# A change to a kernel

A Trainium2 kernel in raw Bass. Each change is traced through the code before it is run; then its result is given, and at the end why.

## The inputs

From the reference program:

~~~python
kernel_name = 'mk_gnn_ffn_d1_gnn_r8_880d69'
~~~

The reference program's inputs, by name, type and shape:

~~~text
x: float32 [1250, 512]
src: int32 [20000]
dst: int32 [20000]
L0_gnn_W1: float32 [512, 512]
L0_gnn_b1: float32 [512]
L0_gnn_W2: float32 [512, 512]
L0_gnn_b2: float32 [512]
L0_ffn_router_w: float32 [8, 512]
L0_ffn_router_b: float32 [8]
L0_ffn_fc1_w: float32 [8, 2048, 512]
L0_ffn_fc1_b: float32 [8, 2048]
L0_ffn_fc2_w: float32 [8, 512, 1024]
L0_ffn_fc2_b: float32 [8, 512]
~~~

## The kernel

This version passes the check below. Parts that the changes do not touch are left out, as marked.

~~~python
from contextlib import ExitStack
import concourse.bass as bass
from concourse import mybir
F32 = mybir.dt.float32
F32R = mybir.dt.float32r
BF16 = mybir.dt.bfloat16
FP16 = mybir.dt.float16
I32 = mybir.dt.int32
ALU = mybir.AluOpType
ACT = mybir.ActivationFunctionType
AX = mybir.AxisListType
P = 128
N = 1250
D = 512
EDGES = 20000
# ... lines 16 to 23 stand in the diff
HID = 1024
CH = 6
ACT_CHUNKS = (1, 3, 2, 4, 5)
CW = KD * D
MAXT = (TOP * N + (P - 1) * EX + EX) // P
MINT = -(-TOP * N // P)
EPS = 1e-5
NO_NODE = 4095
def build(nc, x, src, dst, W1, b1, W2, b2, rw, rb, wall, fc1b, fc2b, out):
    rows_dram = nc.dram_tensor("expert_rows", (( MAXT + 1) * P, D), F32).ap()
    y_dram = nc.dram_tensor("expert_out", ((MAXT + 1) * P, D), F32).ap()
    with ExitStack() as ctx:
        def sb(name, shape, dt, c=ctx):
            return c.enter_context(nc.sbuf_tensor(name, shape, dt))
        def sem(name):
            return ctx.enter_context(nc.semaphore(name))
# ... lines 40 to 52 stand in the diff
def graph_block(nc, outer, env):
    x, src, dst, W1, b1, W2, b2, rw, rb, wall, fc2b = (env[k] for k in (
        "x", "src", "dst", "W1", "b1", "W2", "b2", "rw", "rb", "wall", "fc2b"))
    ident, xres, raw, wts, slots, yslots, gstart, ps = (env[k] for k in (
        "ident", "xres", "raw", "wts", "slots", "yslots", "gstart", "ps"))
    raw_in, scattered, rows_dram, y_dram = env["raw_in"], env["scattered"], env["rows_dram"], env["y_dram"]
    with ExitStack() as ctx:
        def sb(name, shape, dt):
# ... lines 61 to 86 stand in the diff
        stat = sb("stat", [P, 6], F32)
        mv = sb("mv", [P, NT, 2], F32)
        sd = sb("sd", [P, NT], F32)
        rs = sb("rs", [P, NT], F32)
        deg = sb("deg", [P, NT], F32)
        dis = sb("dis", [P, NT], F32)
        t4 = sb("t4", [P, 4, NT], F32)
        ones_b = sb("ones_b", [P, P], BF16)
# ... lines 95 to 100 left out
        top = sb("top", [P, TOP, NT, EX], F32)
        mx = sb("mx", [P, 6, NT], F32)
        mem_b = sb("mem_b", [P, NT, EX], BF16)
        rank = sb("rank", [P, NT, EX], F32)
        e8 = sb("e8", [P, 6, EX], F32)
# ... lines 106 to 113 stand in the diff
        w2_in = sem("w2_in")
        consts_in = sem("consts_in")
        fc2b_in = sem("fc2b_in")
        zero_out = sem("zero_out")
        pool_made = sem("pool_made")
        flags_made = sem("flags_made")
        flags_summed = sem("flags_summed")
        ranges_made = sem("ranges_made")
        dve = sem("dve")
        var_made = sem("var_made")
        root_made = sem("root_made")
        xn_made = sem("xn_made")
        xnT_ps = sem("xnT_ps")
# ... lines 127 to 132 stand in the diff
        counts_out = sem("counts_out")
        ct_ps = sem("ct_ps")
        ct_made = sem("ct_made")
# ... lines 136 to 142 stand in the diff
        agg2_ps = sem("agg2_ps")
        agg2_out = sem("agg2_out")
        lg_ps = sem("lg_ps")
        mem_made = sem("mem_made")
        rank_ps = sem("rank_ps")
# ... lines 148 to 152 left out
        GROUPS = [(0, 512), (512, 1024), (1024, NP)]
        bank = lambda i: ps[:, i, :]
        flat = ps[:, :, :].rearrange("p b n -> p (b n)")
        block = ctx.enter_context(nc.Block())
        @block.sync
        def _(sp):
            sp.dma_start(dst_i[:, :], dst).then_inc(edges_in, 16)
            sp.dma_start(src_i[:, :], src).then_inc(edges_in, 16)
            xt = x[0:(NT - 1) * P, :].rearrange("(t p) d -> p t d", p=P)
            for i in range(3):
                sp.dma_start(xres[:, 3 * i:3 * i + 3, :], xt[:, 3 * i:3 * i + 3, :]).then_inc(x_in[i], 16)
            sp.dma_start(Wg[:, :, :], W1.rearrange("(k p) n -> p k n", p=P)).then_inc(w1_in, 16)
            sp.wait_ge(pool_made, 1)
            sp.dma_start(xres[0:TAIL, NT - 1, :], x[(NT - 1) * P:N, :]).then_inc(x_in[3], 16)
            sp.dma_start(b1c[:, :], b1).then_inc(consts_in, 16)
# ... lines 168 to 175 stand in the diff
                sp.dma_start(rows_dram[g * P:(g + 1) * P, :], zeros).then_inc(zero_out, 16)
            for g in range(MINT + 1, MAXT + 1):
# ... lines 178 to 185 stand in the diff
            def step(ins):
                nonlocal made
                made += 1
                ins.then_inc(pool_made, 1)
                pool.wait_ge(pool_made, made)
            step(pool.memset(xres[:, NT - 1, :], 0.0))
            step(pool.memset(eyez[:, :], 0.0))
            mid = eyez[:, NP - P:NP]
            step(pool.affine_select(out=mid, in_=mid, compare_op=ALU.not_equal, fill=1.0, base=0,
                                    pattern=[[-1, P]], channel_multiplier=1))
            step(pool.memset(ident[:, :], 0.0))
# ... lines 197 to 208 stand in the diff
                                    base=0, pattern=[[1, P]], channel_multiplier=-1))
            step(pool.memset(valid[:, :], 1.0))
            step(pool.affine_select(out=valid[:, :], in_=valid[:, :], compare_op=ALU.is_gt, fill=0.0,
                                    base=N, pattern=[[-P, NT]], channel_multiplier=-1))
            step(pool.iota(iota_e[:, :, :], pattern=[[0, NT], [1, EX]], base=-EX, channel_multiplier=0,
                           allow_small_or_imprecise_dtypes=True))
            step(pool.iota(thr[:, :, :], pattern=[[0, EX], [P, NT]], base=0, channel_multiplier=0,
                           allow_small_or_imprecise_dtypes=True))
            pool.wait_ge(zero_out, 16 * (2 * MAXT + 1 - MINT))
            pool.wait_ge(slots_made, 1)
            for t in range(NT):
                n = P if t < NT - 1 else TAIL
                for k in range(TOP):
                    pool.indirect_dma_start(
                        rows_dram, bass.IndirectOffsetOnAxis(slots[0:n, k, t:t + 1], 0),
                        xn1[0:n, t, :], None).then_inc(scattered, 16)
            pool.wait_ge(scattered, 16 * NT * TOP)
        @block.tensor
        def _(pe):
            pe.wait_ge(flags_made, 1)
            pe.wait_ge(pool_made, 6)
            for a in range(0, NT * ET, 512):
# ... lines 231 to 236 stand in the diff
                return tr
            for t in range(NT + 1):
                if t < NT:
                    pe.wait_ge(xn_made, t + 1)
                    if t >= 2:
                        pe.wait_ge(xnT_made, t - 1)
                    transposes(t, xn[:, t % 2, :], bank(6 + t % 2)).then_inc(xnT_ps, 1)
                if t >= 1:
# ... lines 245 to 247 left out
                    pe.wait_ge(xnT_made, s + 1)
                    if s >= 2:
                        pe.wait_ge(h_made, s - 1)
                    for k in range(KD):
                        mm = pe.matmul(bank(4 + s % 2), xnT[:, s % 2, k, :], Wg[:, k, :],
                                       start=(k == 0), stop=(k == KD - 1))
                    mm.then_inc(h_ps, 1)
# ... lines 255 to 262 stand in the diff
                    n = 3 * b + q
                    if n >= 2:
                        pe.wait_ge(ct_made, n - 1)
                    for k in range(4 * q, min(4 * q + 4, NT)):
                        tr = pe.transpose(bank(6 + n % 2)[:, (k % 4) * P:(k % 4 + 1) * P],
                                          Cs[:, k * P:(k + 1) * P], ident[:, :])
                    tr.then_inc(ct_ps, 1)
            for b in range(NT):
                o = flat[:, 1536 * (b % 2):1536 * (b % 2) + NP + 1]
                if b == 1:
                    pe.wait_ge(h_made, NT)
                if b >= 2:
                    pe.wait_ge(counts_out, b - 1)
                at = NP - P - b * P
# ... lines 277 to 345 stand in the diff
            for s in range(1, NT):
                mm = pe.matmul(bank(2)[:, s * EX:NT * EX], ones_b[:, :], mem[:, 0:(NT - s) * EX],
                               start=False, stop=(s == NT - 1), skip_group_check=True)
            for t in range(NT):
                mm = pe.matmul(bank(5)[:, 0:EX], ones_b[:, :], mem_b[:, t, :], start=(t == 0),
                               stop=(t == NT - 1))
            mm.then_inc(rank_ps, 1)
            pe.wait_ge(fc2b_in, 16)
            for t in range(NT):
# ... lines 355 to 359 left out
                if t >= 2:
                    pe.wait_ge(agg2_out, NT + t - 1)
                pe.matmul(bank(3 + t % 2), cwT[:, t, :], fc2b_sb, start=True, stop=True).then_inc(eb_ps, 1)
        @block.scalar
        def _(act):
# ... lines 365 to 368 left out
            for t in range(NT + 1):
# ... lines 370 to 372 left out
                if t < NT:
                    act.wait_ge(xnT_ps, t + 1)
                    if t >= 2:
                        act.wait_ge(h_ps, t - 1)
                    act.activation(xnT[:, t % 2, :, :].rearrange("p k n -> p (k n)"), bank(6 + t % 2),
                                   ACT.Copy).then_inc(xnT_made, 1)
                if t >= 1:
                    act.wait_ge(h_ps, t)
                    act.activation(h[:, t - 1, :], bank(4 + (t - 1) % 2), ACT.Copy).then_inc(h_made, 1)
            def ct_block(b):
                for q in range(3):
                    n = 3 * b + q
                    m = min(4, NT - 4 * q)
                    act.wait_ge(ct_ps, n + 1)
                    act.activation(CT[:, 4 * q:4 * q + m, b * P:(b + 1) * P],
                                   bank(6 + n % 2)[:, 0:m * P].rearrange("p (k n) -> p k n", k=m),
                                   ACT.Copy).then_inc(ct_made, 1)
            for b in range(NT):
                act.wait_ge(counts_ps, b + 1)
                if b >= 1:
                    ct_needed = 3 * b
                    act.wait_ge(ct_ps, ct_needed)
                act.activation(deg[:, b:b + 1], flat[:, 1536 * (b % 2) + NP:1536 * (b % 2) + NP + 1], ACT.Copy)
                act.activation(Cs[:, :], flat[:, 1536 * (b % 2):1536 * (b % 2) + NP], ACT.Copy)\
# ... lines 397 to 402 stand in the diff
            n = 0
            for lo, hi in GROUPS:
                for j in range(KD):
                    act.wait_ge(agg1_scaled, n + 1)
                    act.activation(h1T[:, j, lo:hi], h1T[:, j, lo:hi], ACT.Relu, bias=b1c[:, j:j + 1])\
                       .then_inc(h1T_made, 1)
                    n += 1
# ... lines 410 to 417 stand in the diff
                if m >= 2:
                    act.wait_ge(lg_ps, m - 1)
                act.activation(xnT[:, m % 2, :, :].rearrange("p k n -> p (k n)"), bank(6 + m % 2),
                               ACT.Copy).then_inc(xnT_made, 1)
            act.wait_ge(var_made, 6 + NT)
            act.activation(mx[:, 3, :], mx[:, 2, :], ACT.Exp).then_inc(root_made, 1)
            for t in range(NT):
                act.wait_ge(cwT_ps, t + 1)
                act.activation(cwT[:, t, :], bank(6 + t % 2)[0:EX, 0:P], ACT.Copy).then_inc(cwT_made, 1)
        @block.vector
        def _(v):
            done = 0
            def link(ins):
                nonlocal done
                done += 1
# ... lines 433 to 443 stand in the diff
                link(v.tensor_tensor(a, y, y, ALU.mult))
                link(v.tensor_tensor(b, a, var, ALU.mult))
                link(v.tensor_scalar(a, b, -0.5, 1.5, ALU.mult, ALU.add))
                link(v.tensor_tensor(y, y, a, ALU.mult))
            def stats(t):
                link(v.bn_stats(stat[:, :], xres[:, t, :]))
                link(v.bn_aggr(mv[:, t, :], stat[:, :]))
            for g in range(4):
                a, b = 3 * g, min(3 * g + 3, NT)
                v.wait_ge(x_in[g], 16)
                if g == 3:
                    v.wait_ge(pool_made, 1)
                for t in range(a, b):
                    stats(t)
                v.tensor_scalar(mv[:, a:b, 1], mv[:, a:b, 1], EPS, None, ALU.add).then_inc(var_made, 1)
                v.wait_ge(root_made, g + 1)
                rsqrt(rs[:, a:b], sd[:, a:b], mv[:, a:b, 1], t4[:, 0, a:b], t4[:, 1, a:b])
                for t in range(a, b):
                    if t >= 2:
# ... lines 463 to 517 stand in the diff
                    v.wait_ge(agg1_ps, n + 1)
# ... lines 519 to 524 stand in the diff
            link(f)
            v.wait_ge(h_ps, 2 * NT)
            for m in range(NT):
                v.wait_ge(agg2_ps, m + 1)
                f = v.scalar_tensor_tensor(xres[:, m, :], bank(3 + m % 2), dis[:, m:m + 1], xres[:, m, :],
                                           ALU.mult, ALU.add)
                f.then_inc(agg2_out, 1)
                v.wait_ge(agg2_out, m + 1)
                stats(m)
                v.tensor_scalar(mv[:, m, 1:2], mv[:, m, 1:2], EPS, None, ALU.add).then_inc(var_made, 1)
                v.wait_ge(var_made, 6 + m)
                v.wait_ge(root_made, 6 + m)
                rsqrt(rs[:, m:m + 1], sd[:, m:m + 1], mv[:, m, 1:2], t4[:, 0, m:m + 1], t4[:, 1, m:m + 1])
# ... lines 538 to 544 stand in the diff
            for k in range(TOP):
                link(v.tensor_reduce(mx[:, k, :], lg[:, :, :], AX.X, ALU.max))
                link(v.tensor_tensor(sc8[:, 0, :, :], lg[:, :, :], bc(mx[:, k, :]), ALU.is_equal))
                link(v.tensor_tensor(sc8[:, 1, :, :], sc8[:, 0, :, :], iota_e[:, :, :], ALU.mult))
                link(v.tensor_reduce(mx[:, 4, :], sc8[:, 1, :, :], AX.X, ALU.min))
                link(v.tensor_tensor(top[:, k, :, :], iota_e[:, :, :], bc(mx[:, 4, :]), ALU.is_equal))
                if k == 0:
                    link(v.scalar_tensor_tensor(lg[:, :, :], top[:, 0, :, :], -3.0e38, lg[:, :, :],
                                                ALU.mult, ALU.add))
            v.tensor_tensor(mx[:, 2, :], mx[:, 1, :], mx[:, 0, :], ALU.subtract).then_inc(var_made, 1)
            link(v.tensor_tensor(sc8[:, 0, :, :], top[:, 0, :, :], top[:, 1, :, :], ALU.add))
            v.tensor_tensor(mem_b[:, :, :], sc8[:, 0, :, :], bc(valid[:, :]), ALU.mult).then_inc(mem_made, 1)
            v.wait_ge(var_made, 6 + NT)
            v.wait_ge(root_made, 6 + NT)
            link(v.tensor_scalar(mx[:, 4, :], mx[:, 3, :], 1.0, None, ALU.add))
            link(v.reciprocal(wts[:, 0, :], mx[:, 4, :]))
            link(v.tensor_tensor(wts[:, 1, :], wts[:, 0, :], mx[:, 3, :], ALU.mult))
# ... lines 562 to 577 left out
            for k in range(TOP):
                link(v.tensor_tensor(sc8[:, 0, :, :], top[:, k, :, :], rank[:, :, :], ALU.mult))
                link(v.tensor_reduce(mx[:, 4, :], sc8[:, 0, :, :], AX.X, ALU.add))
                link(v.tensor_scalar(slots[:, k, :], mx[:, 4, :], 0.0, None, ALU.add))
                link(v.tensor_scalar(yslots[:, k, :], mx[:, 4, :], float(P), None, ALU.add))
            v.sem_inc(slots_made, 1)
            link(v.tensor_tensor(sc8[:, 0, :, :], top[:, 0, :, :], bc(wts[:, 0, :]), ALU.mult))
            link(v.tensor_tensor(sc8[:, 1, :, :], top[:, 1, :, :], bc(wts[:, 1, :]), ALU.mult))
            v.tensor_tensor(sc8[:, 0, :, :], sc8[:, 0, :, :], sc8[:, 1, :, :], ALU.add).then_inc(cw_made, 1)
            for t in range(NT):
                v.wait_ge(eb_ps, t + 1)
                v.tensor_tensor(xres[:, t, :], xres[:, t, :], bank(3 + t % 2), ALU.add).then_inc(agg2_out, 1)
def expert_block(nc, outer, env):
    wall, fc1b, out = env["wall"], env["fc1b"], env["out"]
    ident, xres, raw, wts, yslots, gstart, ps = (env[k] for k in (
        "ident", "xres", "raw", "wts", "yslots", "gstart", "ps"))
    raw_in, rows_dram, y_dram = env["raw_in"], env["rows_dram"], env["y_dram"]
    with ExitStack() as ctx:
        def sb(name, shape, dt):
# ... lines 597 to 602 stand in the diff
        xg = sb("xg", [P, D], F32)
        xhi = sb("xhi", [P, KD, P], F32R)
        xlo = sb("xlo", [P, KD, P], F32R)
        t1 = sb("t1", [P, 2, D], F32)
        sl = sb("sl", [P, 2, D], F32)
        a = sb("a", [P, 2, D], F32)
        ahi = sb("ahi", [P, 2, KD, P], F32R)
        alo = sb("alo", [P, 2, KD, P], F32R)
        ysb = sb("ysb", [P, D], F32)
# ... lines 612 to 637 left out
        bank = lambda i: ps[:, i, :]
# ... lines 639 to 643 left out
        def hi_ready(eng, e, c):
            if c == 0:
                eng.wait_ge(hi_dve, e + 1)
            else:
                eng.wait_ge(hi_act, (CH - 1) * e + ACT_CHUNKS.index(c) + 1)
# ... lines 649 to 653 left out
        def tiles(eng, e):
            first = eng.value_load(gstart[0:1, bass.ds(e, 1)], min_val=0, max_val=MAXT - 1)
            last = eng.value_load(gstart[0:1, bass.ds(e + 1, 1)], min_val=1, max_val=MAXT)
# ... lines 657 to 659 left out
        def _(sp):
# ... lines 661 to 665 left out
            with sp.Fori(0, EX - 1) as e:
                for c in range(CH):
                    hi_ready(sp, e, c)
                    sp.sem_inc(tick, 1)
                    lo_ready(sp, e, c)
                    sp.sem_inc(tick, 1)
                    sp.dma_start(raw[:, c, :], wall[bass.ds(e * CH + CH + c, 1), :, :]
                                 .rearrange("a p n -> (a p) n")).then_inc(raw_in[c], 16)
                sp.wait_ge(bias_free, e + 1)
                load_bias(e + 1)
            for t in range(NT):
                n = P if t < NT - 1 else TAIL
                sp.wait_ge(summed, TOP * (t + 1))
                sp.dma_start(out[t * P:t * P + n, :], xres[0:n, t, :]).then_inc(out_stored, 16)
            sp.wait_ge(out_stored, 16 * NT)
        @block.gpsimd
        def _(pool):
# ... lines 683 to 689 left out
            pool.sem_inc(tick, 1)
            for t in range(NT):
                n = P if t < NT - 1 else TAIL
                for k in range(TOP):
                    pool.indirect_dma_start(
                        yg[0:n, t, k, :], None, y_dram,
                        bass.IndirectOffsetOnAxis(yslots[0:n, k, t:t + 1], 0)).then_inc(got[t], 16)
        @block.tensor
        def _(pe):
            def transposes(to, of):
                for k in range(KD):
                    tr = pe.transpose(to[:, k * P:(k + 1) * P], of[:, k * P:(k + 1) * P], ident[:, :])
                return tr
# ... lines 703 to 705 left out
            pe.sem_inc(fc1_ps, 1)
            def product(o, hi, lo, c, e=None, part=(0, 3 * KD), start=True, stop=True):
                steps = [(k, l, w) for l, w in ((hi, whi), (lo, whi), (hi, wlo)) for k in range(KD)]
                for n in range(*part):
# ... lines 710 to 714 left out
                    mm = pe.matmul(o, l[:, k, :], w[:, c, k, :], start=start and n == 0,
                                   stop=stop and n == len(steps) - 1)
                return mm
            with pe.Fori(0, EX) as e:
                first, last = tiles(pe, e)
                with pe.Fori(first, last) as g:
# ... lines 721 to 726 left out
                    product(bank(0), xhi, xlo, 0, e, (KD, 3 * KD)).then_inc(fc1_ps, 1)
# ... lines 728 to 731 left out
                    product(bank(3), xhi, xlo, 3, e, (KD, 3 * KD)).then_inc(fc1_ps, 1)
# ... lines 733 to 746 left out
        def _(act):
# ... lines 748 to 750 left out
            def store_y(g):
                act.wait_ge(y_ps, g + 1)
                act.activation(ysb[:, :], bank(Y), ACT.Copy).then_inc(y_out, 1)
# ... lines 754 to 763 left out
            with act.Fori(0, EX) as e:
                for c in ACT_CHUNKS:
                    if c == 4:
                        first, last = tiles(act, e)
                        act.wait_ge(y_ps, first + 1)
                    act.wait_ge(raw_in[c], 16 * e + 16)
                    act.activation(chunk(whi, c), raw[:, c, :], ACT.Copy).then_inc(hi_act, 1)
                with act.Fori(first, last) as g:
# ... lines 772 to 782 left out
                    act.sem_inc(tick, 1)
# ... lines 784 to 786 left out
            act.sem_inc(tick, 1)
        @block.vector
        def _(v):
            def lower_x(n):
                v.wait_ge(xhi_made, n)
                v.tensor_tensor(xlo[:, :, :].rearrange("p k n -> p (k n)"), bank(XT),
                                xhi[:, :, :].rearrange("p k n -> p (k n)"), ALU.subtract).then_inc(xlo_made, 1)
            lower_x(1)
            with v.Fori(0, EX) as e:
                v.wait_ge(raw_in[0], 16 * e + 16)
                v.tensor_copy(chunk(whi, 0), raw[:, 0, :]).then_inc(hi_dve, 1)
                for c in range(3):
# ... lines 799 to 801 left out
                    v.tensor_tensor(chunk(wlo, c), raw[:, c, :], chunk(whi, c), ALU.subtract).then_inc(lo_dve, 1)
                first, last = tiles(v, e)
                with v.Fori(first, last) as g:
                    def gate(q):
                        v.wait_ge(fc1_ps, 4 * g + 2 * q + 2)
                        v.tensor_tensor(t1[:, q, :], bank(2 * q), bias[:, q, 0, :], ALU.add).then_inc(t1_made, 1)
                    def up(q):
# ... lines 809 to 813 left out
                        v.tensor_tensor(a[:, q, :], a[:, q, :], sl[:, q, :], ALU.mult).then_inc(a_made, 1)
# ... lines 815 to 826 left out
                v.sem_inc(bias_free, 1)
# ... lines 828 to 868 left out
~~~

## The check

Each version is built for the chip and then run in the instruction-level simulator with its race detector on. The run must end, and the outputs must be finite and agree with the reference within bounds. A version can fail by a data race, a semaphore race, a deadlock, NaN or inf, wrong values, a read of memory that it has not written, or a refusal by the build. The simulator fills memory that was never written with NaN and refuses most reads of bytes that still belong to an earlier tile.

## Change 1, to the kernel above

~~~diff
--- before.py
+++ after.py
@@ -16,8 +16,9 @@
 NT = -(-N // P)
 NP = NT * P
 TAIL = N - (NT - 1) * P
-ET = 2 * -(-EDGES // (2 * P))
-EP = ET // 2
+EG = 4
+GE = -(-EDGES // (EG * P))
+ET = EG * GE
 KD = D // P
 EX = 8
 TOP = 2
@@ -40,13 +41,13 @@
         ps = ctx.enter_context(nc.psum_tensor("ps", [P, 8, 512], F32))
         ident = sb("ident", [P, P], F32)
         xres = sb("xres", [P, NT, D], F32)
-        raw = sb("raw", [P, CH, CW], F32)
         wts = sb("wts", [P, TOP, NT], F32)
         slots = sb("slots", [P, TOP, NT], I32)
         yslots = sb("yslots", [P, TOP, NT], I32)
         gstart = sb("gstart", [1, EX + 1], I32)
+        with nc.sbuf_tensor("raw", [P, CH, CW], F32) as raw:
+            pass
         raw_in = [sem(f"raw_in{c}") for c in range(CH)]
-        router_done = sem("router_done")
         scattered = sem("scattered")
         graph_block(nc, ctx, locals())
         expert_block(nc, ctx, locals())
@@ -61,26 +62,40 @@
             return ctx.enter_context(nc.sbuf_tensor(name, shape, dt))
         def sem(name):
             return ctx.enter_context(nc.semaphore(name))
-        CT = sb("CT", [P, NT, NP], F32)
+        with (nc.sbuf_tensor("hot_d", [P, ET, P], BF16) as hot_d,
+              nc.sbuf_tensor("flags", [P, NT * ET], BF16) as flags):
+            pass
+        with (nc.sbuf_tensor("hhi", [P, NT, D], F32R) as hhi,
+              nc.sbuf_tensor("hlo", [P, NT, D], F32R) as hlo,
+              nc.sbuf_tensor("dis_bc", [P, NP], F32) as dis_bc):
+            pass
+        sb("raw_place", [P, CH, CW], F32)
+        Cs = sb("Cs", [P, NP], F32)
+        with nc.sbuf_tensor("CT", [P, NT, NP], F32) as CT:
+            pass
+        CTr = sb("CTr", [P, NT, NP], F32R)
         h = sb("h", [P, NT, D], F32)
+        with (nc.sbuf_tensor("hot_s", [P, EG, NP], BF16) as hot_s,
+              nc.sbuf_tensor("eyez", [P, 2 * NP], BF16) as eyez,
+              nc.sbuf_tensor("iota", [P, NP], FP16) as iota,
+              nc.sbuf_tensor("src_i", [P, ET], I32) as src_i,
+              nc.sbuf_tensor("dst_i", [P, ET], I32) as dst_i):
+            pass
+        with nc.sbuf_tensor("ranges_row", [1, 2 * NP], F32) as spare:
+            pass
         h1T = sb("h1T", [P, KD, NP], F32)
         xn1 = h1T[:, :, :].rearrange("p a b -> p (a b)").rearrange("p (t d) -> p t d", t=NT)
-        flags = h1T[:, :, :].rearrange("p a b -> p (a b)")[:, 0:NT * ET // 2].bitcast(BF16)
-        spare = h1T[:, :, :].rearrange("p a b -> p (a b)")[:, NT * ET // 2:]
         Wg = sb("Wg", [P, KD, D], F32)
-        Cs = sb("Cs", [P, NP], F32)
-        hot_s = sb("hot_s", [P, 2, NP + 4], BF16)
-        hot_d = sb("hot_d", [P, 2, P], BF16)
-        eyez = sb("eyez", [P, 2 * NP], BF16)
-        iota = sb("iota", [P, NP], FP16)
         xn = sb("xn", [P, 2, D], F32)
         xnT = sb("xnT", [P, 2, KD, P], F32)
-        dis_bc = sb("dis_bc", [P, NP], F32)
         b2_bc = sb("b2_bc", [P, D], F32)
-        src_i = sb("src_i", [P, ET], I32)
-        dst_i = sb("dst_i", [P, ET], I32)
         src_f = sb("src_f", [P, ET], F32)
-        dst_f = sb("dst_f", [P, ET], F32)
+        dst_f = sb("dst_f", [P, ET], FP16)
+        blk_f = sb("blk_f", [P, ET], F32)
+        src_m = sb("src_m", [P, ET], F32)
+        many = sb("many", [P, 1], F32)
+        many_b = sb("many_b", [P, 1], BF16)
+        many_i = sb("many_i", [1, 1], I32)
         b1c = sb("b1c", [P, KD], F32)
         rwT = sb("rwT", [P, KD, EX], F32)
         rb_bc = sb("rb_bc", [P, EX], F32)
@@ -106,8 +121,9 @@
         thr = sb("thr", [P, EX, NT], F32)
         cmp8 = sb("cmp8", [P, EX, NT], F32)
         rng_i = sb("rng_i", [1, 2, NT], I32)
-        cwT = Cs[0:EX, :].rearrange("p (t n) -> p t n", t=NT)
-        fc2b_sb = dis_bc[0:EX, 0:D]
+        h_flat = h[:, :, :].rearrange("p t d -> p (t d)")
+        cwT = h_flat[0:EX, 0:NP].rearrange("p (t n) -> p t n", t=NT)
+        fc2b_sb = h_flat[0:EX, NP:NP + D]
         edges_in = sem("edges_in")
         x_in = [sem(f"x_in{i}") for i in range(4)]
         w1_in = sem("w1_in")
@@ -127,6 +143,7 @@
         xnT_made = sem("xnT_made")
         h_ps = sem("h_ps")
         h_made = sem("h_made")
+        hot_d_made = sem("hot_d_made")
         hot_made = sem("hot_made")
         hot_free = sem("hot_free")
         counts_ps = sem("counts_ps")
@@ -136,7 +153,11 @@
         diag_made = sem("diag_made")
         disbc_ps = sem("disbc_ps")
         disbc_made = sem("disbc_made")
-        h_scaled = sem("h_scaled")
+        dis_made = sem("dis_made")
+        many_summed = sem("many_summed")
+        many_found = sem("many_found")
+        hhi_made = sem("hhi_made")
+        hlo_made = sem("hlo_made")
         agg1_ps = sem("agg1_ps")
         agg1_scaled = sem("agg1_scaled")
         h1T_made = sem("h1T_made")
@@ -168,8 +189,6 @@
             sp.dma_start(rwT[:, :, :], rw.rearrange("(k p) e -> p k e", p=P)).then_inc(consts_in, 16)
             sp.dma_start(rb_bc[:, :], rb.partition_broadcast(P)).then_inc(consts_in, 16)
             sp.dma_start(b2_bc[:, :], b2.partition_broadcast(P)).then_inc(consts_in, 16)
-            for c in range(CH):
-                sp.dma_start(raw[:, c, :], wall[c, :, :]).then_inc(raw_in[c], 16)
             sp.wait_ge(pool_made, 3)
             zeros = eyez[:, 0:2 * D].bitcast(F32)
             for g in range(MAXT + 1):
@@ -178,8 +197,12 @@
                 sp.dma_start(y_dram[g * P:(g + 1) * P, :], zeros).then_inc(zero_out, 16)
             sp.wait_ge(h_ps, NT)
             sp.dma_start(Wg[:, :, :], W2.rearrange("(k p) n -> p k n", p=P)).then_inc(w2_in, 16)
-            sp.wait_ge(agg1_scaled, 3 * KD)
+            sp.wait_ge(hhi_made, NT)
+            sp.wait_ge(hlo_made, NT)
             sp.dma_start(fc2b_sb, fc2b).then_inc(fc2b_in, 16)
+            sp.wait_ge(agg2_ps, NT)
+            for c in range(CH):
+                sp.dma_start(raw[:, c, :], wall[c, :, :]).then_inc(raw_in[c], 16)
         @block.gpsimd
         def _(pool):
             made = 0
@@ -197,12 +220,11 @@
             step(pool.affine_select(out=ident[:, :], in_=ident[:, :], compare_op=ALU.not_equal, fill=1.0,
                                     base=0, pattern=[[-1, P]], channel_multiplier=1))
             step(pool.memset(ones_b[:, :], 1.0))
-            step(pool.iota(iota[:, :], pattern=[[1, NP]], base=0, channel_multiplier=0,
+            step(pool.iota(iota[:, :], pattern=[[1, NP]], base=1, channel_multiplier=0,
                            allow_small_or_imprecise_dtypes=True))
-            step(pool.memset(hot_s[:, :, :], 1.0))
-            step(pool.iota(spare[0:1, 0:ET], pattern=[[1, EP], [0, 2]], base=1, channel_multiplier=0,
+            step(pool.iota(spare[0:1, 0:GE], pattern=[[1, GE]], base=1, channel_multiplier=0,
                            allow_small_or_imprecise_dtypes=True))
-            step(pool.iota(spare[0:1, ET:2 * ET], pattern=[[-1, EP], [0, 2]], base=EP, channel_multiplier=0,
+            step(pool.iota(spare[0:1, GE:2 * GE], pattern=[[-1, GE]], base=GE, channel_multiplier=0,
                            allow_small_or_imprecise_dtypes=True))
             step(pool.memset(ones_f[:, :], 1.0))
             step(pool.affine_select(out=below[:, :], in_=ones_b[:, :], compare_op=ALU.is_gt, fill=0.0,
@@ -231,6 +253,11 @@
                 b = min(a + 512, NT * ET)
                 mm = pe.matmul(flat[0:1, a:b], ones_b[:, 0:1], flags[:, a:b], start=True, stop=True)
             mm.then_inc(flags_summed, 1)
+            def either(large, products):
+                with pe.If(large != 0):
+                    products(CT, lambda part: part.bitcast(F32))
+                with pe.Else():
+                    products(CTr, lambda part: part)
             def transposes(t, of, to):
                 for k in range(KD):
                     tr = pe.transpose(to[:, k * P:(k + 1) * P], of[:, k * P:(k + 1) * P], ident[:, :])
@@ -255,8 +282,8 @@
             n_hot = pe.alloc_register("pe_hot")
             pe.reg_mov(n_hot, 0)
             pe.wait_ge(ranges_made, 1)
-            pe.wait_ge(pool_made, 8)
-            pe.sem_inc(hot_free, 2)
+            pe.wait_ge(hot_d_made, 1)
+            pe.sem_inc(hot_free, EG)
             def ct_block(b):
                 pe.wait_ge(counts_out, b + 1)
                 for q in range(3):
@@ -277,69 +304,86 @@
                 for lo, hi in ((0, 512), (512, 1024), (1024, NP + 1)):
                     pe.matmul(o[:, lo:hi], eyez[:, NP - P:NP], eyez[:, at + lo:at + hi],
                               start=True, stop=False, skip_group_check=True)
-                first = pe.value_load(rng_i[0:1, 0, b:b + 1], min_val=0, max_val=EP - 1)
-                last = pe.value_load(rng_i[0:1, 1, b:b + 1], min_val=1, max_val=EP)
-                with pe.Fori(first, last):
-                    for j in range(2):
+                first = pe.value_load(rng_i[0:1, 0, b:b + 1], min_val=0, max_val=GE - 1)
+                last = pe.value_load(rng_i[0:1, 1, b:b + 1], min_val=1, max_val=GE)
+                with pe.Fori(first, last) as i:
+                    for j in range(EG):
                         pe.reg_add(n_hot, n_hot, 1)
                         pe.wait_ge(hot_made, n_hot)
-                        for lo, hi in ((0, 512), (512, 1024), (1024, NP + 1)):
-                            mm = pe.matmul(o[:, lo:hi], hot_d[:, j, :], hot_s[:, j, lo:hi],
-                                           start=False, stop=False, skip_group_check=True)
-                        mm.then_inc(hot_free, 1)
+                        to_tile = hot_d[:, bass.ds(EG * i + j, 1), :].rearrange("p a n -> p (a n)")
+                        source = hot_s[:, j, :]
+                        for lo, hi in GROUPS:
+                            pe.matmul(o[:, lo:hi], to_tile, source[:, lo:hi],
+                                      start=False, stop=False, skip_group_check=True)
+                        pe.matmul(o[:, NP:NP + 1], to_tile, flags[:, bass.ds(EG * i + (b * ET + j), 1)],
+                                  start=False, stop=False, skip_group_check=True).then_inc(hot_free, 1)
                 pe.matmul(o[:, 0:1], eyez[:, NP - P:NP], eyez[:, 0:1], start=False, stop=True,
                           skip_group_check=True).then_inc(counts_ps, 1)
                 if b >= 1:
                     ct_block(b - 1)
             ct_block(NT - 1)
-            pe.wait_ge(pool_made, 11)
+            pe.wait_ge(dis_made, 1)
+            pe.matmul(bank(5)[0:1, 0:1], many_b[:, :], ones_b[:, 0:1], start=True, stop=True)\
+              .then_inc(many_summed, 1)
+            pe.wait_ge(pool_made, 10)
             for t in range(NT):
                 pe.wait_ge(diag_made, t + 1)
                 mm = pe.matmul(flat[:, t * P:(t + 1) * P], ones_f[:, :], xn[:, t % 2, 0:P],
                                start=(t % 4 == 0), stop=True, skip_group_check=True)
                 mm.then_inc(disbc_ps, 1)
-            n = 0
-            pe.wait_ge(h_scaled, NT)
             pe.wait_ge(ct_made, 3 * NT)
-            for lo, hi in GROUPS:
-                for j in range(KD):
-                    if n >= 2:
-                        pe.wait_ge(agg1_scaled, n - 1)
-                    for k in range(NT):
-                        mm = pe.matmul(bank(3 + n % 2)[:, 0:hi - lo], h[:, k, j * P:(j + 1) * P],
-                                       CT[:, k, lo:hi], start=(k == 0), stop=(k == NT - 1))
-                    mm.then_inc(agg1_ps, 1)
-                    n += 1
+            pe.wait_ge(many_found, 1)
+            large = pe.value_load(many_i[0:1, 0:1], min_val=0, max_val=1)
+            def aggregate1(counts, view):
+                n = 0
+                for lo, hi in GROUPS:
+                    for j in range(KD):
+                        if n >= 2:
+                            pe.wait_ge(agg1_scaled, n - 1)
+                        for i in range(2 * NT):
+                            k, part = i % NT, (hhi, hlo)[i // NT]
+                            if n == 0:
+                                pe.wait_ge((hhi_made, hlo_made)[i // NT], k + 1)
+                            mm = pe.matmul(bank(3 + n % 2)[:, 0:hi - lo], view(part[:, k, j * P:(j + 1) * P]),
+                                           counts[:, k, lo:hi], start=(i == 0), stop=(i == 2 * NT - 1))
+                        mm.then_inc(agg1_ps, 1)
+                        n += 1
+            either(large, aggregate1)
             pe.wait_ge(w2_in, 16)
             for m in range(NT):
                 pe.wait_ge(h1T_made, KD * (m // 4 + 1))
                 if m >= 2:
-                    pe.wait_ge(h_made, NT + m - 1)
+                    pe.wait_ge(hhi_made, NT + m - 1)
+                    pe.wait_ge(hlo_made, NT + m - 1)
                 for k in range(KD):
                     mm = pe.matmul(bank(5 + m % 2), h1T[:, k, m * P:(m + 1) * P], Wg[:, k, :],
                                    start=(k == 0), stop=(k == KD - 1))
                 mm.then_inc(h_ps, 1)
-            pe.wait_ge(h_made, 2 * NT)
             pe.wait_ge(disbc_made, 1)
-            for m in range(NT + 3):
-                if m < NT:
+            def aggregate2(counts, view):
+                for m in range(NT + 2):
+                    if m < NT:
+                        if m >= 2:
+                            pe.wait_ge(agg2_out, m - 1)
+                        for i in range(2 * NT):
+                            k, part = i % NT, (hhi, hlo)[i // NT]
+                            if m == 0:
+                                pe.wait_ge((hhi_made, hlo_made)[i // NT], NT + k + 1)
+                            mm = pe.matmul(bank(3 + m % 2), counts[:, k, m * P:(m + 1) * P],
+                                           view(part[:, k, :]), start=(i == 0), stop=(i == 2 * NT - 1))
+                        mm.then_inc(agg2_ps, 1)
+                    if 1 <= m <= NT:
+                        s = m - 1
+                        pe.wait_ge(xn_made, NT + s + 1)
+                        transposes(s, xn1[:, s, :], bank(6 + s % 2)).then_inc(xnT_ps, 1)
                     if m >= 2:
-                        pe.wait_ge(agg2_out, m - 1)
-                    for k in range(NT):
-                        mm = pe.matmul(bank(3 + m % 2), CT[:, k, m * P:(m + 1) * P], h[:, k, :],
-                                       start=(k == 0), stop=(k == NT - 1))
-                    mm.then_inc(agg2_ps, 1)
-                if 1 <= m <= NT:
-                    s = m - 1
-                    pe.wait_ge(xn_made, NT + s + 1)
-                    transposes(s, xn1[:, s, :], bank(6 + s % 2)).then_inc(xnT_ps, 1)
-                if 2 <= m <= NT + 1:
-                    s = m - 2
-                    pe.wait_ge(xnT_made, NT + s + 1)
-                    for k in range(KD):
-                        mm = pe.matmul(bank(1)[:, s * EX:(s + 1) * EX], xnT[:, s % 2, k, :], rwT[:, k, :],
-                                       start=(k == 0 and s == 0), stop=(k == KD - 1), skip_group_check=True)
-                    mm.then_inc(lg_ps, 1)
+                        s = m - 2
+                        pe.wait_ge(xnT_made, NT + s + 1)
+                        for k in range(KD):
+                            mm = pe.matmul(bank(1)[:, s * EX:(s + 1) * EX], xnT[:, s % 2, k, :], rwT[:, k, :],
+                                           start=(k == 0 and s == 0), stop=(k == KD - 1), skip_group_check=True)
+                        mm.then_inc(lg_ps, 1)
+            either(large, aggregate2)
             pe.wait_ge(mem_made, 1)
             mem = mem_b[:, :, :].rearrange("p t e -> p (t e)")
             pe.matmul(bank(2)[:, 0:NT * EX], below[:, :], mem, start=True, stop=False, skip_group_check=True)
@@ -397,6 +441,9 @@
                    .then_inc(counts_out, 1)
                 ct_block(b)
             root(5, sd[:, :], t4[:, 3, :])
+            act.wait_ge(dis_made, 1)
+            for t in range(NT):
+                act.activation(hhi[:, t, :], h[:, t, :], ACT.Copy, scale=dis[:, t:t + 1]).then_inc(hhi_made, 1)
             act.wait_ge(disbc_ps, NT)
             act.activation(dis_bc[:, :], flat[:, 0:NP], ACT.Copy).then_inc(disbc_made, 1)
             act.wait_ge(consts_in, 64)
@@ -410,8 +457,9 @@
             for m in range(NT):
                 act.wait_ge(h_ps, NT + m + 1)
                 if m == 0:
-                    act.wait_ge(agg1_ps, 12)
-                act.activation(h[:, m, :], bank(5 + m % 2), ACT.Copy, scale=dis[:, m:m + 1]).then_inc(h_made, 1)
+                    act.wait_ge(agg1_ps, 3 * KD)
+                act.activation(hhi[:, m, :], bank(5 + m % 2), ACT.Copy, scale=dis[:, m:m + 1])\
+                   .then_inc(hhi_made, 1)
             for m in range(NT):
                 root(6 + m, sd[:, m:m + 1], mv[:, m, 1:2])
                 act.wait_ge(xnT_ps, NT + m + 1)
@@ -433,11 +481,13 @@
                 ins.then_inc(dve, 1)
                 v.wait_ge(dve, done)
             v.wait_ge(edges_in, 32)
-            link(v.tensor_scalar(src_f[:, :], src_i[:, :], 0.0, None, ALU.add))
-            link(v.tensor_scalar(dst_f[:, :], dst_i[:, :], 0.0, None, ALU.add))
-            link(v.tensor_scalar(dst_i[:, :], dst_i[:, :], 7, None, ALU.arith_shift_right))
+            link(v.tensor_scalar(src_f[:, :], src_i[:, :], 1.0, None, ALU.add))
+            link(v.tensor_scalar(src_i[:, :], dst_i[:, :], P - 1, None, ALU.bitwise_and))
+            v.tensor_scalar(dst_f[:, :], src_i[:, :], 1.0, None, ALU.add)
+            link(v.tensor_scalar(dst_i[:, :], dst_i[:, :], P.bit_length() - 1, None, ALU.arith_shift_right))
+            link(v.tensor_scalar(blk_f[:, :], dst_i[:, :], 0.0, None, ALU.add))
             for b in range(NT):
-                f = v.tensor_scalar(flags[:, b * ET:(b + 1) * ET], dst_i[:, :], float(b), None, ALU.is_equal)
+                f = v.tensor_scalar(flags[:, b * ET:(b + 1) * ET], blk_f[:, :], float(b), None, ALU.is_equal)
             f.then_inc(flags_made, 1)
             def rsqrt(y, s, var, a, b):
                 link(v.reciprocal(y, s))
@@ -463,55 +513,66 @@
                         v.wait_ge(xnT_ps, t - 1)
                     v.tensor_scalar(xn[:, t % 2, :], xres[:, t, :], mv[:, t, 0:1], rs[:, t:t + 1],
                                     ALU.subtract, ALU.mult).then_inc(xn_made, 1)
-                if g == 0:
-                    v.wait_ge(flags_summed, 1)
-                    v.wait_ge(pool_made, 10)
-                    r = spare[0:1, 2 * ET:2 * ET + NT * ET]
-                    r3 = r.rearrange("p (b t) -> p b t", b=NT)
-                    link(v.tensor_scalar(r, flat[0:1, 0:NT * ET], 1.0, None, ALU.min))
-                    r2 = spare[0:1, 2 * ET + NT * ET:2 * ET + 2 * NT * ET]
-                    r23 = r2.rearrange("p (b t) -> p b t", b=NT)
-                    lim = spare[0:1, 2 * ET + 2 * NT * ET:2 * ET + 2 * NT * ET + 4 * NT]
-                    up = spare[0:1, 0:ET].unsqueeze(1).to_broadcast([1, NT, ET])
-                    down = spare[0:1, ET:2 * ET].unsqueeze(1).to_broadcast([1, NT, ET])
-                    link(v.tensor_tensor(r23, r3, up, ALU.mult))
-                    link(v.tensor_reduce(lim[:, 0:NT], r23, AX.X, ALU.max))
-                    link(v.tensor_tensor(r23, r3, down, ALU.mult))
-                    link(v.tensor_reduce(lim[:, NT:2 * NT], r23, AX.X, ALU.max))
-                    link(v.tensor_scalar(lim[:, 0:NT], lim[:, 0:NT], 1.0, None, ALU.max))
-                    link(v.tensor_scalar(lim[:, NT:2 * NT], lim[:, NT:2 * NT], -1.0, float(EP), ALU.mult, ALU.add))
-                    link(v.tensor_scalar(lim[:, 2 * NT:3 * NT], lim[:, 0:NT], -1.0, None, ALU.add))
-                    link(v.tensor_tensor(rng_i[0:1, 0, :], lim[:, NT:2 * NT], lim[:, 2 * NT:3 * NT], ALU.min))
-                    v.tensor_scalar(rng_i[0:1, 1, :], lim[:, 0:NT], 0.0, None, ALU.add).then_inc(ranges_made, 1)
-                    v.wait_ge(ranges_made, 1)
-            v.wait_ge(pool_made, 8)
+            v.wait_ge(flags_summed, 1)
+            v.wait_ge(pool_made, 9)
+            at = 2 * GE
+            row = spare[0:1, at:at + NT * GE]
+            row2 = spare[0:1, at + NT * GE:at + 2 * NT * GE]
+            lim = spare[0:1, at + 2 * NT * GE:at + 2 * NT * GE + 3 * NT].rearrange("p (q b) -> p q b", b=NT)
+            by_tile = lambda a: a.rearrange("p (b i) -> p b i", b=NT)
+            weight = lambda q: spare[0:1, q * GE:(q + 1) * GE].unsqueeze(1).to_broadcast([1, NT, GE])
+            link(v.tensor_reduce(row, flat[0:1, 0:NT * ET].rearrange("p (a j) -> p a j", j=EG), AX.X, ALU.max))
+            link(v.tensor_scalar(row, row, 1.0, None, ALU.min))
+            for q in range(2):
+                link(v.tensor_tensor(by_tile(row2), by_tile(row), weight(q), ALU.mult))
+                link(v.tensor_reduce(lim[:, q, :], by_tile(row2), AX.X, ALU.max))
+            link(v.tensor_scalar(lim[:, 0, :], lim[:, 0, :], 1.0, None, ALU.max))
+            link(v.tensor_scalar(lim[:, 1, :], lim[:, 1, :], -1.0, float(GE), ALU.mult, ALU.add))
+            link(v.tensor_scalar(lim[:, 2, :], lim[:, 0, :], -1.0, None, ALU.add))
+            link(v.tensor_tensor(lim[:, 1, :], lim[:, 1, :], lim[:, 2, :], ALU.min))
+            v.tensor_scalar(rng_i[0:1, 0, :], lim[:, 1, :], 0.0, None, ALU.add)
+            v.tensor_scalar(rng_i[0:1, 1, :], lim[:, 0, :], 0.0, None, ALU.add).then_inc(ranges_made, 1)
+            v.wait_ge(ranges_made, 1)
+            v.tensor_tensor(hot_d[:, :, :], iota[:, 0:P].unsqueeze(1).to_broadcast([P, ET, P]),
+                            dst_f[:, :].unsqueeze(2).to_broadcast([P, ET, P]), ALU.is_equal)\
+             .then_inc(hot_d_made, 1)
             n_hot = v.alloc_register("v_hot")
             v.reg_mov(n_hot, 0)
             for b in range(NT):
-                first = v.value_load(rng_i[0:1, 0, b:b + 1], min_val=0, max_val=EP - 1)
-                last = v.value_load(rng_i[0:1, 1, b:b + 1], min_val=1, max_val=EP)
+                if b >= 1:
+                    v.wait_ge(hot_made, n_hot)
+                link(v.scalar_tensor_tensor(src_m[:, :], blk_f[:, :], float(b), src_f[:, :],
+                                            ALU.is_equal, ALU.mult))
+                first = v.value_load(rng_i[0:1, 0, b:b + 1], min_val=0, max_val=GE - 1)
+                last = v.value_load(rng_i[0:1, 1, b:b + 1], min_val=1, max_val=GE)
                 with v.Fori(first, last) as i:
-                    for j in range(2):
+                    for j in range(EG):
                         v.reg_add(n_hot, n_hot, 1)
                         v.wait_ge(hot_free, n_hot)
-                        v.tensor_scalar(hot_s[:, j, 0:NP], iota[:, :], src_f[:, bass.ds(2 * i + j, 1)], None,
-                                        ALU.is_equal)
-                        v.tensor_scalar(hot_d[:, j, :], iota[:, b * P:(b + 1) * P],
-                                        dst_f[:, bass.ds(2 * i + j, 1)], None, ALU.is_equal).then_inc(hot_made, 1)
+                        v.tensor_scalar(hot_s[:, j, :], iota[:, :],
+                                        src_m[:, bass.ds(EG * i + j, 1)], None, ALU.is_equal)\
+                         .then_inc(hot_made, 1)
             v.wait_ge(counts_out, NT)
             v.tensor_scalar(t4[:, 3, :], deg[:, :], 1.0, None, ALU.add).then_inc(var_made, 1)
             v.wait_ge(var_made, 5)
             v.wait_ge(root_made, 5)
             rsqrt(dis[:, :], sd[:, :], t4[:, 3, :], t4[:, 0, :], t4[:, 1, :])
+            link(v.tensor_reduce(many[:, :], deg[:, :], AX.X, ALU.max))
+            v.tensor_scalar(many_b[:, :], many[:, :], 4000.0, None, ALU.is_gt).then_inc(dis_made, 1)
             for t in range(NT):
                 if t >= 2:
                     v.wait_ge(disbc_ps, t - 1)
                 v.tensor_scalar(xn[:, t % 2, 0:P], ident[:, :], dis[:, t:t + 1], None, ALU.mult)\
                  .then_inc(diag_made, 1)
+            v.wait_ge(many_summed, 1)
+            v.tensor_scalar(many_i[0:1, :], bank(5)[0:1, 0:1], 1.0, None, ALU.min).then_inc(many_found, 1)
             v.wait_ge(h_made, NT)
             for t in range(NT):
-                v.tensor_scalar(h[:, t, :], h[:, t, :], dis[:, t:t + 1], None, ALU.mult).then_inc(h_scaled, 1)
+                v.wait_ge(hhi_made, t + 1)
+                v.scalar_tensor_tensor(hlo[:, t, :], h[:, t, :], dis[:, t:t + 1], hhi[:, t, :],
+                                       ALU.mult, ALU.subtract).then_inc(hlo_made, 1)
             v.wait_ge(disbc_made, 1)
+            v.wait_ge(zero_out, 16 * (2 * MAXT + 1 - MINT))
             n = 0
             for lo, hi in GROUPS:
                 for j in range(KD):
@@ -519,6 +580,11 @@
                     v.tensor_tensor(h1T[:, j, lo:hi], bank(3 + n % 2)[:, 0:hi - lo], dis_bc[:, lo:hi], ALU.mult)\
                      .then_inc(agg1_scaled, 1)
                     n += 1
+            for m in range(NT):
+                v.wait_ge(h_ps, NT + m + 1)
+                v.wait_ge(hhi_made, NT + m + 1)
+                v.scalar_tensor_tensor(hlo[:, m, :], bank(5 + m % 2), dis[:, m:m + 1], hhi[:, m, :],
+                                       ALU.mult, ALU.subtract).then_inc(hlo_made, 1)
             v.wait_ge(consts_in, 64)
             for t in range(NT):
                 f = v.tensor_tensor(xres[:, t, :], xres[:, t, :], b2_bc[:, :], ALU.add)
@@ -538,7 +604,7 @@
                 v.tensor_scalar(xn1[:, m, :], xres[:, m, :], mv[:, m, 0:1], rs[:, m:m + 1],
                                 ALU.subtract, ALU.mult).then_inc(xn_made, 1)
             v.wait_ge(lg_ps, NT)
-            v.wait_ge(pool_made, 16)
+            v.wait_ge(pool_made, 15)
             bc = lambda a: a.unsqueeze(2).to_broadcast([P, NT, EX])
             link(v.tensor_tensor(lg[:, :, :], bank(1)[:, 0:NT * EX].rearrange("p (t e) -> p t e", t=NT),
                                  rb_bc[:, :].unsqueeze(1).to_broadcast([P, NT, EX]), ALU.add))
@@ -597,6 +663,7 @@
             return ctx.enter_context(nc.sbuf_tensor(name, shape, dt))
         def sem(name):
             return ctx.enter_context(nc.semaphore(name))
+        sb("raw_place2", [P, CH, CW], F32)
         whi = sb("whi", [P, CH, KD, D], F32R)
         wlo = sb("wlo", [P, CH, KD, D], F32R)
         bias = sb("bias", [P, 2, 2, D], F32)
~~~

### Trace

1. Hunks in order.
   - Constants: EG=4, GE=ceil(20000/512)=40, ET=160.
   - Outer block: `raw` is allocated and released at an address R. `router_done` goes.
   - Graph allocation: released groups (`hot_d`, `flags`), (`hhi`, `hlo`, `dis_bc`), `CT`, (`hot_s`, `eyez`, `iota`, `src_i`, `dst_i`) and `spare`, each covered by a later tensor.
   - `cwT` and `fc2b_sb` move into `h`.
   - New semaphores: `hot_d_made`, `dis_made`, `many_summed`, `many_found`, `hhi_made`, `hlo_made`.
   - sync: the `raw` loads move to the end.
   - gpsimd: one memset is removed and the iota bases change.
   - tensor: `either`, groups of four, the `many` sum, split aggregations.
   - scalar: `hhi` is written twice.
   - vector: edge decoding, ranges, `hot_d`, `src_m`, `many`, `hlo`.
   - Expert block: `raw_place2`.

2. Addresses, taking released bytes as reused by the next allocation.
   - At R: `hot_d` 160*128*2=40960 plus `flags` 1600*2=3200 gives 44160. `hhi`+`hlo`+`dis_bc` = 20480+20480+5120 = 46080. `raw_place` = 6*2048*4 = 49152. All fit.
   - Under `h1T` (20480): `hot_s` 10240, `eyez` 5120, `iota` 2560, two edge arrays of 640, total 19200. `spare` is 10240, exactly over `hot_s`.
   - The graph block loses separate buffers, so it does not grow. The expert block swaps `raw` for `raw_place2`.

3. Pool count: xres 1, eyez 2, mid 3, ident 4 and 5, ones_b 6, iota 7, two spare rows 8 and 9, ones_f 10, below 11, valid 12 and 13, iota_e 14, thr 15. The waits 9, 10 and 15 match. The PE wait for 6 covers `eyez` and `ones_b`.

4. Edge arithmetic. `src_f` is src+1. `dst_f` is (dst&127)+1, at most 128, exact in FP16. `iota` runs 1..1280, also exact. Does padding count? If the hidden preparation pads with NO_NODE=4095, its block is 31, so every flag is 0 and `src_m` is 0, which equals no entry of `iota`. The unlinked `dst_f` write is followed by linked VectorE work and the `ranges_made` wait before `hot_d` reads it.

5. Ranges. `flat[0:1, 0:1600]` covers banks 0 to 3. Folding by 4 gives 400 values, 40 per tile. `spare` uses 80+400+400+30=910 of 2560. The read now follows all four statistics groups. Can PE overwrite banks 0 to 3 meanwhile? Its intervening work targets banks 4 to 7, and the count matmuls follow `pe.wait_ge(ranges_made, 1)`. `hot_s` then overwrites `spare` after that same wait on VectorE.

6. Hot loop. PE seeds `hot_free` with 4. Trip 1, j=0: VectorE waits for 1, writes slot 0, `hot_made` 1; PE waits for 1 and frees to 5. Slot 0 is rewritten at n_hot=5, which requires that fifth increment. A middle trip keeps the lead of four. For b>=1, `v.wait_ge(hot_made, n_hot)` precedes the `src_m` rewrite. Last group: 4*39+3=159, inside 160. The flags index for b=9 is 1440+159=1599. The degree column lands at 1280, in the seeded range.

7. `many`. PE writes bank 5 after `dis_made`, so after the degree and count reads (`counts_out` 10). VectorE reads it after `many_summed`. PE next uses banks 0 to 2, then waits for `many_found` before banks 3 and 4; bank 5 is rewritten later still. No collision.

8. First `hhi`/`hlo`. ACT writes `hhi` after `dis_made`, which follows all counts, so `hot_d` is dead. `dis_bc` overwrites `flags` after `disbc_ps` NT. VectorE waits `hhi_made` t+1 and writes `hlo`. Cycle check: ACT's `hhi` loop needs only `dis_made`; VectorE's diagonal loop needs `disbc_ps`, which PE produces; PE's first product needs both halves, all produced without PE's product. The chain ends.

9. `h1T` is written over `eyez` while zero-fill DMAs might still read it. Is that open? `v.wait_ge(zero_out, 16 * (2 * MAXT + 1 - MINT))` counts MAXT+1 plus MAXT-MINT transfers, exactly all of them.

10. Second layer. ACT reads bank 5+m%2 and VectorE reads it after `hhi_made` NT+m+1, by which time ACT may be on the other bank. PE rewrites it at m+2 after both semaphores reach NT+m+1. Overwriting `hhi` waits `agg1_ps` 12, and `hlo` follows through `hhi_made`. The Trainium skill warns that ScalarE and VectorE on one bank and quadrant collide; this order keeps them apart.

11. `aggregate2` has 12 trips. m=0: product only. m=1: transposes of tile 0. m=2: logits of tile 0. m=11: logits of tile 9. Transposing tile s reuses bank 6+s%2 after the previous trip waited `xnT_made` for s-2.

12. Tail. `fc2b` goes into `h` floats 1280..1791 after `hhi_made` and `hlo_made` reach NT, the last reads of `h`. The `raw` loads wait `agg2_ps` NT. The skill's TensorE page has matmuls finish in program order, so all reads of `hhi` and `hlo` are over; the `dis_bc` reads precede through `agg1_scaled` and `h1T_made`. The expert block waits `raw_in` as before.

13. `CT` and `CTr`. ACT writes only `CT[:, 4 * q:4 * q + m, ...]`, as F32. With `large`=0, PE reads `CTr`, F32R, never written under that name. Are the bytes the same? `CT` is released just before `CTr` of equal size, so the address coincides; `ct_made` 30 orders the writes. The memory is written, and integers up to about 4001 need 12 bits. Larger ones take the F32 branch. Whether a tool attributes bytes to the released name, or asks the writer to round for F32R, no printed line settles. The Trainium skill does not say.

14. Weighing. Counts, banks and overlays close on printed waits. The riskiest access is the `CTr` read of bytes written through `CT`; `pe.wait_ge(ct_made, 3 * NT)` and the identical address supply its data. A refusal over the names remains possible, with ownership (G) ahead of an F32R build check. The forecast is a pass with that reservation.

Verdict before the run: it passes the check (chance of passing: 66 in 100).

### Result

The version read memory that it had not written, or went out of bounds.

~~~text
RuntimeError: Attempt to read data for sbuf tensor CTr (id: 21) accessed memory that's potentially conflicting with
  - CT (line 74, 
~~~

## Trying a fix

The message refuses a read of `CTr` (id 21) because its bytes still belong to `CT`, allocated at line 74; it is cut after that. Step 13 left this open. `ct_block` writes only `CT`, 30 increments of `ct_made`; with `large` 0, `aggregate1` then reads `CTr`, which the line `CTr = sb("CTr", [P, NT, NP], F32R)` lays over it and nothing writes. A repair can write `CTr` as F32R when `large` is 0, yet leave `CT` exact otherwise. A second 51200-byte buffer is likely too big, so VectorE copies in place, the first point where `many_i` is known. `many_found` reaching 2 releases PE for both aggregations. The other printed overlays are written under the name that reads them.

~~~diff
--- before.py
+++ after.py
@@ -333,5 +333,5 @@
                 mm.then_inc(disbc_ps, 1)
             pe.wait_ge(ct_made, 3 * NT)
-            pe.wait_ge(many_found, 1)
+            pe.wait_ge(many_found, 2)
             large = pe.value_load(many_i[0:1, 0:1], min_val=0, max_val=1)
             def aggregate1(counts, view):
@@ -567,4 +567,11 @@
             v.wait_ge(many_summed, 1)
             v.tensor_scalar(many_i[0:1, :], bank(5)[0:1, 0:1], 1.0, None, ALU.min).then_inc(many_found, 1)
+            v.wait_ge(many_found, 1)
+            v.wait_ge(ct_made, 3 * NT)
+            large = v.value_load(many_i[0:1, 0:1], min_val=0, max_val=1)
+            with v.If(large != 0):
+                v.sem_inc(many_found, 1)
+            with v.Else():
+                v.tensor_copy(CTr[:, :, :], CT[:, :, :]).then_inc(many_found, 1)
             v.wait_ge(h_made, NT)
             for t in range(NT):
~~~

The copy gives `CTr` its own F32R write, exact for counts up to 4000, and either branch brings `many_found` to 2. ACT reaches `ct_made` 30 without needing this copy, so no wait cycle appears, and no space is added. The risks are the in-place access under two names, a VectorE branch, and a later fault in `aggregate2` or the expert block that the refusal hid. A pass is likelier than not. Chance of passing: 72 in 100.

The patched version passed the check.

The run bears out that the check asks for a write under the name `CTr`, and the patch supplies one. For counts up to 4000 the copy puts the same values back into the same bytes, so it likely only quiets the check; it was not run on a chip. The message's read of `CTr` puts `large` at 0, so the new branch that leaves `CT` alone is not proven. The patch gives up an overlap: PE's first product and VectorE's first `hlo` write now wait for the copy of all of `CT`.

## Why change 1 failed

The rule that decides the case is the check's, as printed: the simulator refuses most reads of bytes that still belong to an earlier tile. Before the change `CT = sb("CT", [P, NT, NP], F32)` was lasting, and ACT's writes and PE's reads used that one name.

On a chip the reported fault is likely harmless: the bytes are the same and the wait orders them. Not run.

The trace in hindsight. Step 13 went wrong where it wrote "Whether a tool attributes bytes to the released name [...] no printed line settles". The section "The check" settles the question of ownership. Step 14 then ranked a refusal over ownership as a mere reservation, and let the identical address and `pe.wait_ge(ct_made, 3 * NT)` stand in for ownership, though they supply only data and order.

The other overlays show the difference in the printed code. `hhi` and `hlo` over `hot_d`, and `h1T` over `eyez`, are written under the new name before they are read; `raw_place` is never read. The patched version puts `CTr` on the same footing, by a write under its own name before PE's first product.

Of the deciding counts, those of step 2 (46080 and 19200), step 3 (the pool order to 15) and step 6 (index 1599) hold when recounted.

To carry over. When a change overlays two SBUF tensors, list for each name its reads and the writes under that name that come before them; under this check most reads are refused while their bytes still belong to the earlier tensor, as when they were written only through the released tensor's name, whatever semaphore orders the two.
